# A change to a kernel

A Trainium2 kernel in raw Bass. Each change is traced through the code before it is run; then its result is given, and at the end why.

## The inputs

From the reference program:

~~~python
kernel_name = 'mk_cond_seq_d2_seqx_r8_99d3f7'
~~~

The reference program's inputs, by name, type and shape:

~~~text
x: float32 [8, 256, 128]
itok_B_34_63: int32 [8]
fside_Bx16xSxS_0: float32 [8, 16, 256, 256]
itok_B_0_15: int32 [8]
mask_Bx1xSxS_bk0: bool [8, 1, 256, 256]
L0_cond_W_ada: float32 [128, 256]
L0_cond_b_ada: float32 [256]
L0_cond_Wq: float32 [128, 128]
L0_cond_bq: float32 [128]
L0_cond_Wk: float32 [128, 128]
L0_cond_bk: float32 [128]
L0_cond_Wv: float32 [128, 128]
L0_cond_bv: float32 [128]
L0_cond_Wo: float32 [128, 128]
L0_cond_bo: float32 [128]
L0_cond_W1: float32 [128, 512]
L0_cond_b1: float32 [512]
L0_cond_W2: float32 [512, 128]
L0_cond_b2: float32 [128]
L0_cond_g2: float32 [128]
L0_cond_beta2: float32 [128]
L1_cond_down_W: float32 [32, 128]
L1_cond_down_b: float32 [32]
L1_cond_up_W: float32 [128, 32]
L1_cond_up_b: float32 [128]
L1_cond_expert_W: float32 [16, 32, 32]
L1_cond_expert_b: float32 [16, 32]
L1_cond_domain_emb: float32 [16, 32]
L1_cond_ln_gamma: float32 [128]
L1_cond_ln_beta: float32 [128]
~~~

## The kernel

This version passes the check below. Parts that the changes do not touch are left out, as marked.

~~~python
import concourse.bass as bass
from concourse import mybir
from contextlib import ExitStack
def cond_seq_kernel(nc, x, tstep, fside, domain, mask, wts, cols, rows, down, up, expert,
                    identf, identb, out):
    fp32 = mybir.dt.float32
    bf16 = mybir.dt.bfloat16
    i32 = mybir.dt.int32
    u8 = mybir.dt.uint8
    ALU = mybir.AluOpType
    ACT = mybir.ActivationFunctionType
    B, S, D = x.shape
    H = fside.shape[1]
    HD = D // H
    P = 128
    QT = S // P
    FF = 4
    A = down.shape[1]
    NE = 16
    G = 4
    NG = H // G
    QS = float(HD) ** -0.5
# ... lines 23 to 26 left out
    NPARTS = 3
    POOL_MASKED = (3, 7, 11, 15)
    AHEAD = 3
    KROWS = NPARTS * NPARTS * HD
    WHOLE = 8
    LAG = 4
    TAU1 = 6.28125
    TAU2 = 0.0019350051879882812
    TAU3 = 6.283185307179586 - TAU1 - TAU2
# ... lines 36 to 42 stand in the diff
            return ctx.enter_context(nc.sbuf_tensor(name, shape, dt))
        def sem(name):
            return ctx.enter_context(nc.semaphore(name))
        wts_sb = sb("wts_sb", [P, wts.shape[1]])
        WQ, WK, WV, WO = (wts_sb[:, i * D:(i + 1) * D] for i in range(4))
# ... lines 48 to 51 left out
        (BADA_S, BADA_H, BQ, BK, G2, BETA2, B2, FREQ, PHASE, ECOL, DOWNB, BO) = range(12)
        B1 = 12
        def col(i, n=1, p=P):
            return cols_sb[0:p, i:i + n]
        rows_sb = sb("rows_sb", [P, 3, D])
        down_sb = sb("down_sb", [P, P])
        up_sb = sb("up_sb", [A + 1, D])
# ... lines 59 to 65 left out
        z1 = sb("z1", [P, 2, QT, D])
        x1T = sb("x1T", [P, 2, S])
# ... lines 68 to 73 stand in the diff
        vaug = sb("vaug", [P, 2, QT, H, 32])
        mask_sb = sb("mask_sb", [P, 2, QT, S], u8)
        maskb = sb("maskb", [P, 2, QT, S], bf16)
        F = sb("F", [P, RING, G, QT, S])
# ... lines 78 to 92 left out
        x3T = sb("x3T", [P, B, S])
        hid = sb("hid", [P, B, S])
        adapter = sb("adapter", [P, B, D])
        expert_sb = hid[0:A + 1, :, :].rearrange("p b s -> p (b s)")[:, 0:expert.shape[1]]
        q_head = x3T
        head_rows = sb("head_rows", [P, H])
        head_scale = sb("head_scale", [P, H])
        head_bias = sb("head_bias", [P, H])
        emb = sb("emb", [P, 8, B])
        emb_i = sb("emb_i", [P, B], i32)
        dom_i = sb("dom_i", [A + 1, B], i32)
        dom = sb("dom", [A + 1, 6, B])
        ada = sb("ada", [P, 2, B])
        qbias = sb("qbias", [P, 1])
        wsel = sb("wsel", [A + 1, B, A + 1])
# ... lines 108 to 112 left out
        banks = [ctx.enter_context(nc.psum_tensor(f"bank{i}", [P, 512], fp32)) for i in range(8)]
        SB = banks[0:2]
        ZB = banks[2:4]
        CB = banks[4]
        MA, MB, MC = banks[5:8]
# ... lines 118 to 121 left out
        def ff_bank(c):
            return SB[1] if c == B - 1 else MA
        def ff_tiles(c):
            if c < B - 1:
                return u, th
            return (F[:, 0, 0:2, :, :].rearrange("p h t k -> p (h t) k"),
# ... lines 128 to 135 stand in the diff
            t_in dom_in ones_set adapter_pads head_set qbias_set q_head_ready
            emb_x emb_sin emb_exp emb_silu ada_mm ada_ready dom_ready wsel_mm wsel_ready adapter_mm adapter_ready
            exponent_set eps_added stats1 rstd1_ready z1_ready t1_done x1T_ready x1bT_ready qkp_done qk_ready
            rest_ready part2_ready parts_ready
            vp_done v_ready maskb_ready scores_done scores_read vec_centered act_centered pool_masked
            nan_ready turned probs_ready ctx_done ctxA_ready tc_done rsum_fixed rsum_inv
            ctxn_ready tc2_done ctxT_ready o_done x2_ready stats2 rstd2_ready z2_ready
# ... lines 143 to 146 left out
        sm = {n: sem(n) for n in names}
# ... lines 148 to 151 left out
        k_in = [sem(f"k_in{i}") for i in range(2)]
        parts_out = [sem(f"parts_out{i}") for i in range(2)]
# ... lines 154 to 172 left out
        def _(sp):
            def load_x(b):
                sp.dma_start(x_sb[:, b, :, :], x[b].rearrange("(t p) d -> p t d", p=P)).then_inc(x_in[b], 16)
            def load_mask(b):
                if b >= 2:
                    sp.wait_ge(sm["maskb_ready"], b - 1)
                sp.dma_start(mask_sb[:, b % 2, :, :],
                             mask[b, 0].rearrange("(t p) k -> p t k", p=P)).then_inc(mask_in[b % 2], 16)
            def load_bias(b, g):
                r = (b * NG + g) % RING
                if b >= 2:
                    sp.wait_ge(sm["turned"], H * (b - 2) + G * (g + 1))
                sp.dma_start(F[:, r, :, :, :],
                             fside[b, G * g:G * (g + 1)].rearrange("h (t p) k -> p h t k", p=P)
                             ).then_inc(f_in[r], 16)
            sp.dma_start(emb_i[:, :], tstep.rearrange("(o b) -> o b", o=1).to_broadcast([P, B])
                         ).then_inc(sm["t_in"], 16)
            sp.dma_start(cols_sb[:, :], cols).then_inc(sm["cols_in"], 16)
# ... lines 191 to 222 stand in the diff
                                 .rearrange("p h s -> p (h s)"),
                                 qparts_dram[b % 2].rearrange("i d h s -> (i d) (h s)")[:, h0 * S:H * S]
                                 ).then_inc(q_in[b % 2], 16)
                if b == 0:
# ... lines 227 to 243 stand in the diff
                    sp.wait_ge(sm["y_ready"], 1)
                elif q == 1:
                    sp.wait_ge(sm["y_shifted"], 1)
                else:
                    sp.wait_ge(sm["last_ready"], FINAL[q] + QT * nb)
                sp.dma_start(out[b0:b0 + nb].rearrange("b (t p) d -> p (b t) d", p=P),
                             y[:, b0:b0 + nb, :, :].rearrange("p b t d -> p (b t) d")
                             ).then_inc(sm["out_done"], 16)
            sp.wait_ge(sm["out_done"], 16 * len(GROUPS))
        @block.gpsimd
        def _(pool):
# ... lines 255 to 257 left out
            pool.memset(vaug[:, :, :, :, HD:HD + 1], 1.0).then_inc(sm["ones_set"], 1)
            def nan_fix(n):
# ... lines 260 to 262 left out
                pool.tensor_scalar(nanfix[:, n % 2, :, :], mx[:, n % 2, :, :], 2.0, 0.0,
# ... lines 264 to 276 stand in the diff
                pool.wait_ge(f_in[r], 16 * ((n * NG + h // G) // RING + 1))
                pool.wait_ge(sm["maskb_ready"], n + 1)
                z = F[:, r, h % G, :, :]
                pool.tensor_tensor(out=z, in0=z, in1=maskb[:, n % 2, :, :], op=ALU.add
                                   ).then_inc(sm["pool_masked"], 1)
            eps_added = [0]
            def rstd_of(dst, var, done):
                eps_added[0] += 1
                pool.tensor_scalar(dst, var, EPS, None, ALU.add).then_inc(sm["eps_added"], 1)
# ... lines 286 to 288 left out
            def rstd1_out(t0, t1):
                pool.wait_ge(sm["stats1"], 2 * t1)
                rstd_of(rstd1[:, t0:t1], mv1[:, t0:t1, 1], sm["rstd1_ready"])
# ... lines 292 to 307 left out
            def adapter_pads():
                pool.wait_ge(sm["ada_ready"], 2)
                pool.memset(adapter[:, :, :], 0.0).then_inc(sm["adapter_pads"], 1)
                pool.memset(down_sb[:, A:P], 0.0).then_inc(sm["adapter_pads"], 1)
                pool.wait_ge(sm["adapter_pads"], 2)
                pool.memset(wsel[A:A + 1, :, 0:A], 0.0).then_inc(sm["adapter_pads"], 1)
                pool.wait_ge(sm["adapter_pads"], 3)
                pool.memset(wsel[A:A + 1, :, A:A + 1], 1.0).then_inc(sm["adapter_pads"], 1)
                pool.wait_ge(sm["adapter_pads"], 4)
            def hid_pads(n):
                pool.wait_ge(sm["wsel_mm"], 1)
                pool.memset(hid[:, :, :], 0.0).then_inc(sm["adapter_pads"], 1)
                pool.wait_ge(sm["adapter_pads"], 5)
                pool.memset(hid[A:A + 1, :, :], 1.0).then_inc(sm["adapter_pads"], 1)
                pool.wait_ge(sm["adapter_pads"], 6)
            def gamma_beta(j):
# ... lines 324 to 328 left out
                pool.tensor_tensor(out=yt, in0=yt, in1=rows_sb[:, 2:3, :].to_broadcast([P, 2 * QT, D]),
                                   op=ALU.add).then_inc(sm["y_ready"], 1)
            table = {3: [(qk_rest_out, -1)],
                     6: [(lambda b: qk_part3(b, 1), -1), (lambda b: qk_part3(b, 0), -1)],
# ... lines 333 to 342 stand in the diff
                    if c is not None and h + AHEAD in POOL_MASKED:
                        mask_scores(c, h + AHEAD)
                    for f, back in table.get(h, []):
                        c = item(n, back)
                        if c is not None and (back != -1 or c > 1):
                            f(c)
                    for f, *args in drain.get((n, h), []):
# ... lines 350 to 358 left out
        def _(act):
            act.wait_ge(sm["emb_x"], 6)
            nc.scalar.activation(emb[:, 3, :], emb[:, 2, :], ACT.Sin).then_inc(sm["emb_sin"], 1)
            act.wait_ge(sm["emb_sin"], 1)
            nc.scalar.activation(emb[:, 4, :], emb[:, 3, :], ACT.Exp, scale=-1.0).then_inc(sm["emb_exp"], 1)
            act.wait_ge(sm["cols_in"], 16)
            nc.scalar.activation(qbias[:, :], col(BQ), ACT.Copy, scale=QS).then_inc(sm["qbias_set"], 1)
            def x1T_out(b):
                act.wait_ge(sm["t1_done"], b + 1)
# ... lines 368 to 374 stand in the diff
                if b >= 3:
                    act.wait_ge(sm["o_done"], b - 2)
                nc.scalar.activation(x1bT[:, b % 3, :], x1T[:, b % 2, :], ACT.Identity, bias=col(BO)
                                     ).then_inc(sm["x1bT_ready"], 1)
            def mask_bias(b):
# ... lines 380 to 382 left out
                    act.wait_ge(sm["pool_masked"], len(POOL_MASKED) * (b - 1))
# ... lines 384 to 405 stand in the diff
                act.wait_ge(sm["turned"], k + 1)
                if k >= NPT:
                    act.wait_ge(sm["ctx_done"], (k - NPT) // G + 1)
                nc.scalar.activation(PT[:, k % NPT, :, :], ZB[k % 2][:, :].rearrange("p (t q) -> p t q", t=QT),
                                     ACT.Exp, scale=(-1.0 if center_engine(h) == "act" else 1.0)
# ... lines 411 to 425 left out
            def ctxT_out(c):
# ... lines 427 to 429 left out
                nc.scalar.activation(ctxT[:, :], MB[:, 0:S], ACT.Copy).then_inc(sm["ctxT_ready"], 1)
# ... lines 431 to 442 left out
            def th_out(c, j):
# ... lines 444 to 447 left out
                nc.scalar.activation(tc[:, 2 * j:2 * j + 2, :], uc[:, 2 * j:2 * j + 2, :], ACT.Tanh,
                                     scale=0.851).then_inc(sm["th_ready"], 1)
# ... lines 450 to 459 left out
            def gelu(b):
                act.wait_ge(sm["hid_ready"], b + 1)
                nc.scalar.activation(hid[0:A, b, :], hid[0:A, b, :], ACT.Gelu).then_inc(sm["ghid_ready"], 1)
            def adapter_out(k):
                act.wait_ge(sm["adapter_mm"], k + 1)
                act.wait_ge(sm["adapter_pads"], 1)
                nc.scalar.activation(adapter[0:A + 1, 4 * k:4 * k + 4, :].rearrange("p b d -> p (b d)"),
                                     (MB, MC)[k][0:A + 1, :], ACT.Copy).then_inc(sm["adapter_ready"], 1)
            def norm3_out(j):
                act.wait_ge(sm["nmr_ready"], j + 1)
                for i in range(2 * QT * j, 2 * QT * (j + 1)):
                    t = i % (2 * QT)
                    nc.scalar.activation(y[:, i // QT, i % QT, :], UB[j][:, t * D:(t + 1) * D], ACT.Identity,
                                         bias=nmr3[:, i:i + 1], scale=rstd3[:, i:i + 1]
                                         ).then_inc(sm["y_norm"], 1)
            table = {0: [(x1T_out, -1)], 2: [(hT_out, 2), (qk_out, -1)],
                     6: [(lambda c: th_out(c, 0), 2)], 7: [(lambda c: th_out(c, 1), 2)],
# ... lines 477 to 491 stand in the diff
                    if c is not None and center_engine(at) == "act":
                        center(c, at)
                    t = turning(n, h)
                    if t is not None:
                        probs(*t)
                    w = using(n, h)
                    if w is not None and w[1] % 2 == 1:
# ... lines 499 to 505 stand in the diff
        @block.vector
        def _(dve):
            def stats1(t0, t1):
                for t in range(t0, t1):
                    if t % QT == 0:
                        dve.wait_ge(x_in[t // QT], 16)
                    nc.vector.bn_stats(st1[:, t, :], x_sb[:, t // QT, t % QT, :]).then_inc(sm["stats1"], 1)
                for t in range(t0, t1):
                    dve.wait_ge(sm["stats1"], t0 + t + 1)
                    nc.vector.bn_aggr(mv1[:, t, :], st1[:, t, :]).then_inc(sm["stats1"], 1)
            dve.wait_ge(sm["t_in"], 16)
            dve.wait_ge(sm["cols_in"], 16)
            nc.vector.tensor_copy(emb[:, 0, :], emb_i[:, :]).then_inc(sm["emb_x"], 1)
            dve.wait_ge(sm["emb_x"], 1)
            nc.vector.tensor_scalar(emb[:, 1, :], emb[:, 0, :], RESCALE / STEPS_T, None, ALU.mult
                                    ).then_inc(sm["emb_x"], 1)
            dve.wait_ge(sm["emb_x"], 2)
            nc.vector.tensor_scalar(emb[:, 0, :], emb[:, 1, :], col(FREQ), None, ALU.mult
                                    ).then_inc(sm["emb_x"], 1)
            dve.wait_ge(sm["emb_x"], 3)
# ... lines 526 to 536 left out
            nc.vector.tensor_scalar(emb[:, 1, :], col(PHASE).to_broadcast([P, B]), 6.283185307179586, None,
                                    ALU.mult).then_inc(sm["emb_x"], 1)
            dve.wait_ge(sm["emb_x"], 4)
            nc.vector.tensor_tensor(out=emb[:, 5, :], in0=emb[:, 0, :], in1=emb[:, 1, :], op=ALU.add
                                    ).then_inc(sm["emb_x"], 1)
            dve.wait_ge(sm["emb_x"], 5)
            nc.vector.tensor_scalar(emb[:, 2, :], emb[:, 5, :], 3.1415925, -3.1415925, ALU.min, ALU.max
                                    ).then_inc(sm["emb_x"], 1)
# ... lines 545 to 551 stand in the diff
                                                   rstd1[:, k:k + 1], ALU.subtract, ALU.mult)
                last.then_inc(sm["z1_ready"], 1)
            stats1(0, QT)
            dve.wait_ge(sm["emb_exp"], 1)
            link(nc.vector.tensor_scalar(emb[:, 5, :], emb[:, 4, :], 1.0, None, ALU.add))
# ... lines 557 to 567 stand in the diff
            dve.wait_ge(sm["head_set"], 1)
            dve.wait_ge(sm["qbias_set"], 1)
# ... lines 570 to 575 stand in the diff
                                        op=ALU.subtract).then_inc(sm["rest_ready"], 1)
                dve.wait_ge(sm["rest_ready"], k + 1)
                nc.vector.tensor_copy(parts[:, w, 1, :], qk_rest[:, w, :]).then_inc(sm["part2_ready"], 1)
# ... lines 579 to 585 stand in the diff
                dchain = [0]
                def dlink(ins):
                    dchain[0] += 1
                    ins.then_inc(sm["dom_ready"], 1)
                    dve.wait_ge(sm["dom_ready"], dchain[0])
                dlink(nc.vector.tensor_copy(dom[:, 0, :], dom_i[:, :]))
                dlink(nc.vector.tensor_scalar(dom[:, 1, :], dom[:, 0, :], 0.0, float(NE - 1), ALU.max, ALU.min))
                dlink(nc.vector.tensor_tensor(out=dom[:, 2, :], in0=dom[:, 0, :], in1=dom[:, 1, :],
                                              op=ALU.is_equal))
                dlink(nc.vector.tensor_scalar(dom[:, 3, :], dom[:, 1, :], col(ECOL, 1, E1), None, ALU.is_equal))
                dlink(nc.vector.tensor_tensor(out=dom[:, 4, :], in0=dom[:, 3, :], in1=dom[:, 2, :], op=ALU.mult))
                dlink(nc.vector.tensor_scalar(dom[A:E1, 4, :], dom[A:E1, 2, :], -1.0, 1.0, ALU.mult, ALU.add))
# ... lines 598 to 607 stand in the diff
                if h % G == 0:
                    dve.wait_ge(f_in[r], 16 * ((n * NG + h // G) // RING + 1))
# ... lines 610 to 613 left out
                for t in range(QT):
                    last = nc.vector.tensor_tensor_reduce(
                        out=F[:, r, h % G, t, :], in0=SB[h % 2][:, t * S:(t + 1) * S], in1=F[:, r, h % G, t, :],
                        scale=1.0, scalar=-3.4e38, op0=ALU.add, op1=ALU.max,
# ... lines 618 to 626 left out
            def v_out(b):
# ... lines 628 to 637 left out
                last.then_inc(sm["v_ready"], 1)
# ... lines 639 to 673 left out
            def u_out(c, j):
# ... lines 675 to 677 left out
                nc.vector.tensor_tensor(out=ff_tiles(c)[0][:, 2 * j:2 * j + 2, :],
                                        in0=(MB, MC)[j][:, :].rearrange("p (f s) -> p f s", f=2),
                                        in1=col(B1 + 2 * j, 2).unsqueeze(2).to_broadcast([P, 2, S]),
                                        op=ALU.add).then_inc(sm["u_ready"], 1)
            def halve_w2(n):
                dve.wait_ge(sm["w2_in"], 16)
                nc.vector.tensor_scalar(W2, W2, 0.5, None, ALU.mult).then_inc(sm["w2_halved"], 1)
            def g_out(c, j):
# ... lines 686 to 688 left out
                nc.vector.scalar_tensor_tensor(uu, tc[:, 2 * j:2 * j + 2, :], 1.0, uu, ALU.add, ALU.mult
# ... lines 690 to 696 stand in the diff
            def up_tile(q, i):
# ... lines 698 to 706 left out
            def scale_shift(q):
# ... lines 708 to 713 left out
                nc.vector.tensor_tensor(out=yt, in0=yt, in1=rows_sb[:, 2:3, :].to_broadcast([P, 2 * QT, D]),
                                        op=ALU.add).then_inc(sm["y_shifted"], 1)
# ... lines 716 to 721 left out
            def norm3_beta(q):
                dve.wait_ge(sm["rstd3_ready"], q + 1)
                for t, i in enumerate(group_tiles(q)):
                    dve.wait_ge(sm["last_step"], FINAL[q] + t + 1)
                    yt = y[:, i // QT, i % QT, :]
                    nc.vector.scalar_tensor_tensor(yt, yt, rstd3[:, i:i + 1], rows_sb[:, 2, :],
                                                   ALU.mult, ALU.add).then_inc(sm["last_ready"], 1)
            table = {0: [(norm2, 2)], 4: [(lambda c: u_out(c, 0), 2)],
                     5: [(qk_part2, -1)], 6: [(lambda c: u_out(c, 1), 2), (v_out, 0)],
# ... lines 731 to 740 stand in the diff
                              (norm3_gamma, 2), (norm3_beta, 2), (scale_shift, 1), (norm3_stats, 3),
                              (norm3_gamma, 3), (norm3_stats, 4), (norm3_gamma, 4), (norm3_beta, 3),
                              (norm3_beta, 4)]}
            for n in STEPS:
                for h in range(H):
                    c = item(n, 0)
                    if c is not None:
# ... lines 748 to 750 left out
                        if h == H - 1 and center_engine(h) == "vec":
# ... lines 752 to 759 stand in the diff
        @block.tensor
        def _(pe):
            mm = nc.tensor.matmul
            def turn(dst, src, start=True, stop=True):
                return mm(dst, src, idf[:, :], start=start, stop=stop, is_transpose=True)
            def turn_z1(b):
# ... lines 766 to 782 stand in the diff
                    last = mm(MA[:, t * D:(t + 1) * D], x1T[:, b % 2, t * P:(t + 1) * P], WV, start=True, stop=True)
                last.then_inc(sm["vp_done"], 1)
            def score(n, h):
                bank = SB[h % 2]
# ... lines 787 to 790 left out
                whole = n == 0 and h < WHOLE
                if whole:
                    pe.wait_ge(sm["q_head_ready"], h + 1)
# ... lines 794 to 800 stand in the diff
                if on_pe:
                    mm(bank[:, :], idb[:, :], maskb[:, n % 2, :, :].rearrange("p t s -> p (t s)"),
# ... lines 803 to 811 left out
            def turn_scores(c, h):
                k = H * c + h
                bank = ZB[k % 2]
# ... lines 815 to 823 left out
            def context(c, g):
                pe.wait_ge(sm["probs_ready"], H * c + G * (g + 1))
                if g == 0:
                    pe.wait_ge(sm["v_ready"], c + 1)
# ... lines 828 to 836 left out
            def turn_ctx(c):
                pe.wait_ge(sm["ctxA_ready"], 2 * (c + 1))
                if c == 0:
                    pe.wait_ge(sm["adapter_ready"], 2)
# ... lines 841 to 881 left out
            def ff2(c):
                if c == 0:
                    pe.wait_ge(sm["w2_halved"], 1)
                if c < B - 1:
                    pe.wait_ge(sm["v_ready"], min(c + 3, B))
                else:
                    pe.wait_ge(sm["ctxn_ready"], B)
                bank, uc = ff_bank(c), ff_tiles(c)[0]
# ... lines 890 to 896 left out
            def down_project(c):
# ... lines 898 to 901 left out
                mm(ff_bank(c)[:, S:2 * S], down_sb[:, :], x3T[:, c, :], start=True, stop=True).then_inc(sm["dn_done"], 1)
            pe.wait_ge(sm["w_in"], 16)
            pe.wait_ge(sm["emb_silu"], 8)
            mm(MC[:, 0:B], WADA[:, 0:D], emb[:, 7, :], start=True, stop=True)
            mm(MC[:, B:2 * B], WADA[:, D:2 * D], emb[:, 7, :], start=True, stop=True).then_inc(sm["ada_mm"], 1)
            turn_z1(0)
            project_qk(0)
# ... lines 909 to 924 stand in the diff
                    last = mm((MB, MC)[k][0:A + 1, (b % 4) * D:(b % 4 + 1) * D], wsel[:, b, :], up_sb[:, :],
                              start=True, stop=True)
                last.then_inc(sm["adapter_mm"], 1)
            def up_project(b):
                q = next(i for i, g in enumerate(GROUPS) if b in g)
                if b == 0:
                    pe.wait_ge(sm["adapter_ready"], 2)
# ... lines 932 to 941 left out
                for t in range(QT):
                    o = UB[q][:, (at * QT + t) * D:(at * QT + t + 1) * D]
                    mm(o, hid[:, b, t * P:(t + 1) * P], adapter[:, b, :], start=True, stop=False)
                    last = turn(o, x3T[:, b, t * P:(t + 1) * P], start=False, stop=True)
                if b == GROUPS[q][-1]:
                    last.then_inc(sm["up_done"], 1)
            table = {0: [(turn_z1, -1)], 2: [(turn_z2, 2), (project_qk, -1)], 4: [(lambda c: ff1(c, 0), 2)],
# ... lines 949 to 956 stand in the diff
                              (out_project, z), (up_project, 1), (up_project, 2), (up_project, 3),
                              (up_project, 4), (turn_z2, z), (up_project, 5), (ff1, z, 0), (ff1, z, 1),
                              (ff2, y2), (ff2, z), (down_project, y2), (down_project, z), (up_project, y2),
                              (up_project, z)]}
            for n in STEPS:
                for h in range(H):
# ... lines 963 to 966 left out
                    if t is not None:
                        turn_scores(*t)
                    w = using(n, h)
                    if w is not None:
# ... lines 971 to 978 stand in the diff
def kernel(**inputs):
# ... lines 980 to 987 left out
    B, S, D = a["x"].shape
    H = a["fside_Bx16xSxS_0"].shape[1]
    A = a["L1_cond_down_W"].shape[0]
    NE = a["L1_cond_expert_W"].shape[0]
    P, half = 128, D // 2
# ... lines 993 to 1007 left out
    expert = np.zeros((A + 1, A * A + 2 * A), f32)
# ... lines 1009 to 1012 left out
    up = np.concatenate([L1("up_W").T, L1("up_b")[None, :]], axis=0)
# ... lines 1014 to 1029 left out
~~~

## The check

Each version is built for the chip and then run in the instruction-level simulator with its race detector on. The run must end, and the outputs must be finite and agree with the reference within bounds. A version can fail by a data race, a semaphore race, a deadlock, NaN or inf, wrong values, a read of memory that it has not written, or a refusal by the build. The simulator fills memory that was never written with NaN and refuses most reads of bytes that still belong to an earlier tile.

## Change 1, to the kernel above

~~~diff
--- before.py
+++ after.py
@@ -36,7 +36,7 @@
     RESCALE, STEPS_T = 4000.0, 100.0
     ROUND = 12582912.0
     qparts_dram = nc.dram_tensor("qparts_dram", [2, NPARTS, HD, H, S], bf16).ap()
-    kparts_dram = nc.dram_tensor("kparts_dram", [2, NPARTS, NPARTS, HD, H, S], bf16).ap()
+    kparts_dram = nc.dram_tensor("kparts_dram", [2, 2 * NPARTS - 1, HD, H, S], bf16).ap()
     ctx = ExitStack()
     with ctx:
         def sb(name, shape, dt=fp32):
@@ -68,6 +68,7 @@
         x1bT = sb("x1bT", [P, 3, S])
         qkf = sb("qkf", [P, 2, S])
         parts = sb("parts", [P, 2, NPARTS, S], bf16)
+        parts_next = sb("parts_next", [P, 2, NPARTS, S], bf16)
         qk_rest = sb("qk_rest", [P, 2, S])
         qstack = sb("qstack", [P, 2, H, S], bf16)
         kstack = sb("kstack", [P, 2, H, S], bf16)
@@ -128,8 +129,14 @@
                     F[:, 0, 2:4, :, :].rearrange("p h t k -> p (h t) k"))
         def qk_exact(b):
             return u[:, 0:2, :] if b == 0 else qkf
+        def parts_of(b):
+            return parts_next if b == 1 else parts
+        def z1T_of(b):
+            return MC[:, 0:S] if b == 1 else MA[:, 0:S]
+        def k_bank(b):
+            return MC[:, S:2 * S] if b == 1 else MA[:, S:2 * S]
         def q_bank(b):
-            return MB if b == 0 else MA
+            return (MB[:, 0:S], MB[:, S:2 * S])[b] if b < 2 else MA[:, 0:S]
         def turned_ctx_banks(c):
             return SB if c == B - 1 else (MB, MC)
         names = """w_in w2_in w2_halved cols_in rows_in down_in up_in expert_in idf_in idb_in
@@ -191,32 +198,37 @@
             load_x(0)
             sp.dma_start(wts_sb[:, :6 * D], wts[:, :6 * D]).then_inc(sm["w_in"], 16)
             sp.dma_start(idf[:, :], identf).then_inc(sm["idf_in"], 16)
+            load_x(1)
             load_mask(0)
             sp.dma_start(idb[:, :], identb).then_inc(sm["idb_in"], 16)
+            load_bias(0, 0)
             sp.dma_start(dom_i[:, :], domain.rearrange("(o b) -> o b", o=1).to_broadcast([A + 1, B])
                          ).then_inc(sm["dom_in"], 16)
-            load_bias(0, 0)
-            load_x(1)
             load_bias(0, 1)
             load_bias(0, 2)
             for b in range(B):
                 if b >= 1:
                     load_mask(b)
+                if b >= 2:
                     load_bias(b, 0)
                 sp.wait_ge(sm["parts_ready"], 2 * b + 1)
-                for i in range(NPARTS):
-                    sp.dma_start(kparts_dram[b % 2, :, i].rearrange("j d h s -> (d h) j s"),
-                                 parts[:, 1, :, :]).then_inc(parts_out[1], 16)
+                for i, n in ((0, NPARTS), (NPARTS, NPARTS - 1)):
+                    sp.dma_start(kparts_dram[b % 2, i:i + n].rearrange("j d h s -> (d h) j s"),
+                                 parts_of(b)[:, 1, 0:n, :]).then_inc(parts_out[1], 16)
                 sp.wait_ge(sm["parts_ready"], 2 * b + 2)
                 sp.dma_start(qparts_dram[b % 2].rearrange("i d h s -> (d h) i s"),
-                             parts[:, 0, :, :]).then_inc(parts_out[0], 16)
+                             parts_of(b)[:, 0, :, :]).then_inc(parts_out[0], 16)
+                if b == 1:
+                    load_bias(1, 0)
                 if b >= 2:
                     sp.wait_ge(sm["scores_done"], H * (b - 1))
                 h0 = WHOLE if b == 0 else 0
-                sp.wait_ge(parts_out[1], 16 * NPARTS * (b + 1))
-                sp.dma_start(kstack[0:KROWS, b % 2, h0:H, :].rearrange("p h s -> p (h s)"),
-                             kparts_dram[b % 2].rearrange("j i d h s -> (j i d) (h s)")[:, h0 * S:H * S]
-                             ).then_inc(k_in[b % 2], 16)
+                sp.wait_ge(parts_out[1], 16 * 2 * (b + 1))
+                for i in range(NPARTS):
+                    sp.dma_start(kstack[i * NPARTS * HD:(i + 1) * NPARTS * HD, b % 2, h0:H, :]
+                                 .rearrange("p h s -> p (h s)"),
+                                 kparts_dram[b % 2, i:i + NPARTS].rearrange("j d h s -> (j d) (h s)")[:, h0 * S:H * S]
+                                 ).then_inc(k_in[b % 2], 16)
                 sp.wait_ge(parts_out[0], 16 * (b + 1))
                 for j in range(NPARTS):
                     sp.dma_start(qstack[j * NPARTS * HD:(j + 1) * NPARTS * HD, b % 2, h0:H, :]
@@ -227,17 +239,17 @@
                     sp.dma_start(rows_sb[:, :, :], rows.rearrange("(o r) d -> o r d", o=1).to_broadcast([P, 3, D])
                                  ).then_inc(sm["rows_in"], 16)
                     load_x(2)
+                if b == 1:
+                    load_x(3)
+                    sp.dma_start(expert_sb, expert).then_inc(sm["expert_in"], 16)
+                    sp.dma_start(up_sb[:, :], up).then_inc(sm["up_in"], 16)
                 for g in range(3 if b == 0 else 1, NG):
                     load_bias(b, g)
-                if b == 0:
-                    load_x(3)
-                    sp.dma_start(expert_sb, expert).then_inc(sm["expert_in"], 16)
                 if b == 1:
                     for i in range(4, B):
                         load_x(i)
                     sp.dma_start(wts_sb[:, 6 * D:], wts[:, 6 * D:]).then_inc(sm["w2_in"], 16)
                     sp.dma_start(down_sb[:, 0:A], down).then_inc(sm["down_in"], 16)
-                    sp.dma_start(up_sb[:, :], up).then_inc(sm["up_in"], 16)
             for q in (0, 2, 1, 3, 4):
                 b0, nb = GROUPS[q][0], len(GROUPS[q])
                 if q == 0:
@@ -264,13 +276,13 @@
                                    ALU.mult, ALU.mult).then_inc(sm["nan_ready"], 1)
             def qk_rest_out(b):
                 pool.wait_ge(sm["qk_ready"], 4 * (b + 1))
-                if b >= 1:
-                    pool.wait_ge(sm["part2_ready"], b + 1)
-                pool.tensor_tensor(out=qk_rest[:, :, :], in0=qkf[:, :, :], in1=parts[:, :, 0, :],
+                if b == 1:
+                    pool.wait_ge(sm["parts_ready"], 2)
+                pool.tensor_tensor(out=qk_rest[:, :, :], in0=qkf[:, :, :], in1=parts_of(b)[:, :, 0, :],
                                    op=ALU.subtract).then_inc(sm["rest_ready"], 1)
             def qk_part3(b, w):
                 pool.wait_ge(sm["part2_ready"], b + 2)
-                pool.tensor_tensor(out=parts[:, w, 2, :], in0=qk_rest[:, w, :], in1=parts[:, w, 1, :],
+                pool.tensor_tensor(out=parts_of(b)[:, w, 2, :], in0=qk_rest[:, w, :], in1=parts_of(b)[:, w, 1, :],
                                    op=ALU.subtract).then_inc(sm["parts_ready"], 1)
             def mask_scores(n, h):
                 r = (n * NG + h // G) % RING
@@ -333,10 +345,11 @@
                      14: [(rstd2_out, 1)], 15: [(nan_fix, 0)]}
             pool.wait_ge(sm["exponent_set"], 1)
             rstd1_out(0, QT)
+            rstd1_out(QT, 2 * QT)
             adapter_pads()
-            rstd1_out(QT, 2 * QT)
-            drain = {(0, 3): [(qk_rest_out, 1)], (0, 4): [(qk_part3, 1, 1), (qk_part3, 1, 0)],
-                     (0, 10): [(rstd1_out, 2 * QT, 4 * QT)], (1, 10): [(hid_pads, 1)], (1, 12): [(rstd1_out, 4 * QT, B * QT)]}
+            drain = {(0, 0): [(qk_rest_out, 1)], (0, 2): [(qk_part3, 1, 1), (qk_part3, 1, 0)],
+                     (0, 10): [(rstd1_out, 2 * QT, 3 * QT)], (1, 6): [(rstd1_out, 3 * QT, 4 * QT)],
+                     (1, 10): [(hid_pads, 1)], (1, 12): [(rstd1_out, 4 * QT, B * QT)]}
             for n in range(-1, B):
                 for h in range(H):
                     c = item(n, 0)
@@ -368,7 +381,7 @@
                 act.wait_ge(sm["ada_ready"], 2)
                 if b >= 2:
                     act.wait_ge(sm["vp_done"], b - 1)
-                nc.scalar.activation(x1T[:, b % 2, :], MA[:, 0:S], ACT.Identity, bias=ada[:, 1, b:b + 1],
+                nc.scalar.activation(x1T[:, b % 2, :], z1T_of(b), ACT.Identity, bias=ada[:, 1, b:b + 1],
                                      scale=ada[:, 0, b:b + 1]).then_inc(sm["x1T_ready"], 1)
             def residual_out(b):
                 act.wait_ge(sm["x1T_ready"], b + 1)
@@ -384,22 +397,28 @@
                 nc.scalar.activation(maskb[:, b % 2, :, :], mask_sb[:, b % 2, :, :], ACT.Copy,
                                      scale=MASKED).then_inc(sm["maskb_ready"], 1)
             def qk_out(b):
-                if b >= 1:
-                    act.wait_ge(sm["qkp_done"], 2 * b + 2)
+                act.wait_ge(sm["qkp_done"], 2 * b + 2)
+                if b >= 2:
                     act.wait_ge(sm["rest_ready"], b + 1)
                     act.wait_ge(parts_out[0], 16 * b)
-                    act.wait_ge(parts_out[1], 16 * NPARTS * b)
-                for w, src, bias, scale in ((1, MA[:, S:2 * S], col(BK), 1.0),
-                                            (0, q_bank(b)[:, 0:S], qbias[:, :], QS)):
-                    if b == 0:
-                        act.wait_ge(sm["qkp_done"], 2 - w)
-                    for dst in (qk_exact(b)[:, w, :], parts[:, w, 0, :]):
-                        nc.scalar.activation(dst, src, ACT.Identity, bias=bias, scale=scale
-                                             ).then_inc(sm["qk_ready"], 1)
-            def q_heads(b):
+                    act.wait_ge(parts_out[1], 16 * 2 * b)
+                for w in (1, 0):
+                    qk_exact_out(b, w)
+                    qk_part1_out(b, w)
+            def qk_from(b, w, dst):
+                src, bias, scale = ((k_bank(b), col(BK), 1.0) if w else (q_bank(b), qbias[:, :], QS))
+                nc.scalar.activation(dst, src, ACT.Identity, bias=bias, scale=scale).then_inc(sm["qk_ready"], 1)
+            def qk_exact_out(b, w):
+                if b == 0:
+                    act.wait_ge(sm["qkp_done"], 2 - w)
+                qk_from(b, w, qk_exact(b)[:, w, :])
+            def qk_part1_out(b, w):
+                qk_from(b, w, parts_of(b)[:, w, 0, :])
+            def q_heads(b, h0, h1):
                 act.wait_ge(sm["head_set"], 3)
-                for h in range(WHOLE):
-                    nc.scalar.activation(q_head[:, h, :], q_bank(b)[:, 0:S], ACT.Identity, bias=head_bias[:, h:h + 1],
+                act.wait_ge(sm["qkp_done"], 2)
+                for h in range(h0, h1):
+                    nc.scalar.activation(q_head[:, h, :], q_bank(b), ACT.Identity, bias=head_bias[:, h:h + 1],
                                          scale=head_scale[:, h:h + 1]).then_inc(sm["q_head_ready"], 1)
             def probs(c, h):
                 k = H * c + h
@@ -477,15 +496,25 @@
                      5: [(residual_out, -1)], 9: [(mask_bias, -1)], 10: [(x3_out, 2), (ctxT_out, 1)],
                      12: [(x2_out, 1)], 13: [(hid_out, 2)]}
             y2, z = B - 2, B - 1
-            drain = {(-1, 3): [(q_heads, 0)],
-                     (0, 2): [(x1T_out, 1)], (0, 3): [(qk_out, 1)],
-                     (1, 4): [(adapter_out, 0), (adapter_out, 1)],
+            drain = {(1, 4): [(adapter_out, 0), (adapter_out, 1)],
                      (B, 3): [(hT_out, y2)],
                      (B, 5): [(gelu, 0), (th_out, y2, 0), (gelu, 1), (ctxT_out, z), (th_out, y2, 1), (gelu, 2),
                               (x2_out, z), (gelu, 3), (gelu, 4), (gelu, 5), (hT_out, z), (norm3_out, 0),
                               (th_out, z, 0), (th_out, z, 1), (norm3_out, 1), (x3_out, y2), (x3_out, z),
                               (hid_out, y2), (gelu, y2), (hid_out, z), (gelu, z)]}
             mask_bias(0)
+            x1T_out(0)
+            qk_exact_out(0, 1)
+            q_heads(0, 0, 1)
+            qk_part1_out(0, 1)
+            q_heads(0, 1, 2)
+            qk_exact_out(0, 0)
+            qk_part1_out(0, 0)
+            q_heads(0, 2, 3)
+            x1T_out(1)
+            q_heads(0, 3, 5)
+            qk_out(1)
+            q_heads(0, 5, WHOLE)
             for n in STEPS:
                 for h in range(H):
                     c, at = item((H * n + h - 1) // H, 0), (h - 1) % H
@@ -499,7 +528,8 @@
                         ctxA_out(w[0], w[1] // 2)
                     for f, back in table.get(h, []) if n < B else []:
                         c = item(n, back)
-                        if c is not None and not (f is mask_bias and c == 0) and not (f in (x1T_out, qk_out) and c == 1):
+                        if c is not None and not (f is mask_bias and c == 0) and not (
+                                f in (x1T_out, qk_out) and c < 2):
                             f(c)
                     for f, *args in drain.get((n, h), []):
                         f(*args)
@@ -545,7 +575,7 @@
             def norm1(b):
                 if b >= 2:
                     dve.wait_ge(sm["t1_done"], b - 1)
-                dve.wait_ge(sm["rstd1_ready"], b + 1 if b < 3 else 3 if b == 3 else 4)
+                dve.wait_ge(sm["rstd1_ready"], min(b, 4) + 1)
                 for t in range(QT):
                     k = b * QT + t
                     last = nc.vector.tensor_scalar(z1[:, b % 2, t, :], x_sb[:, b, t, :], mv1[:, k, 0:1],
@@ -557,11 +587,6 @@
             link(nc.vector.reciprocal(emb[:, 6, :], emb[:, 5, :]))
             link(nc.vector.tensor_tensor(out=emb[:, 7, :], in0=emb[:, 3, :], in1=emb[:, 6, :], op=ALU.mult))
             norm1(0)
-            dve.wait_ge(sm["ada_mm"], 1)
-            nc.vector.tensor_scalar(ada[:, 0, :], MC[:, 0:B], col(BADA_S), 1.0, ALU.add, ALU.add
-                                    ).then_inc(sm["ada_ready"], 1)
-            nc.vector.tensor_scalar(ada[:, 1, :], MC[:, B:2 * B], col(BADA_H), None, ALU.add
-                                    ).then_inc(sm["ada_ready"], 1)
             dve.wait_ge(sm["idf_in"], 16)
             nc.vector.tensor_reduce(head_rows[:, :], idf[:, :].rearrange("p (d h) -> p h d", h=H),
                                     mybir.AxisListType.X, ALU.add).then_inc(sm["head_set"], 1)
@@ -570,6 +595,13 @@
             nc.vector.tensor_scalar(head_scale[:, :], head_rows[:, :], QS, None, ALU.mult).then_inc(sm["head_set"], 1)
             nc.vector.tensor_scalar(head_bias[:, :], head_rows[:, :], qbias[:, 0:1], None, ALU.mult
                                     ).then_inc(sm["head_set"], 1)
+            dve.wait_ge(sm["ada_mm"], 1)
+            nc.vector.tensor_scalar(ada[:, 0, :], MC[:, 0:B], col(BADA_S), 1.0, ALU.add, ALU.add
+                                    ).then_inc(sm["ada_ready"], 1)
+            nc.vector.tensor_scalar(ada[:, 1, :], MC[:, B:2 * B], col(BADA_H), None, ALU.add
+                                    ).then_inc(sm["ada_ready"], 1)
+            stats1(QT, 2 * QT)
+            norm1(1)
             for k, w in enumerate((1, 0)):
                 dve.wait_ge(sm["qk_ready"], 2 * (k + 1))
                 nc.vector.tensor_tensor(out=qk_rest[:, w, :], in0=qk_exact(0)[:, w, :], in1=parts[:, w, 0, :],
@@ -579,7 +611,6 @@
                 dve.wait_ge(sm["part2_ready"], k + 1)
                 nc.vector.tensor_tensor(out=parts[:, w, 2, :], in0=qk_rest[:, w, :], in1=parts[:, w, 1, :],
                                         op=ALU.subtract).then_inc(sm["parts_ready"], 1)
-            stats1(QT, 2 * QT)
             def domains(n):
                 dve.wait_ge(sm["dom_in"], 16)
                 E1 = A + 1
@@ -598,10 +629,11 @@
                 assert dchain[0] == 6
             def wsel_out(n):
                 dve.wait_ge(sm["wsel_mm"], 1)
-                nc.vector.tensor_copy(wsel[0:A, :, 0:A].rearrange("o b a -> o a b"),
-                                      MC[0:A, 0:A * B].rearrange("o (a b) -> o a b", b=B)
-                                      ).then_inc(sm["wsel_ready"], 1)
-                nc.vector.tensor_copy(wsel[0:A, :, A], MC[0:A, A * B:A * B + B]).then_inc(sm["wsel_ready"], 1)
+                for j in range(G):
+                    nc.vector.tensor_copy(wsel[0:A, :, 0:A].rearrange("o b (k j) -> o k b j", j=G)[:, :, :, j],
+                                          MC[A * j:A * (j + 1), 0:A // G * B].rearrange("o (k b) -> o k b", b=B)
+                                          ).then_inc(sm["wsel_ready"], 1)
+                nc.vector.tensor_copy(wsel[0:A, :, A], MC[0:A, A // G * B:A // G * B + B]).then_inc(sm["wsel_ready"], 1)
             def scores(n, h):
                 r = (n * NG + h // G) % RING
                 dve.wait_ge(sm["scores_done"], H * n + h + 1)
@@ -690,7 +722,7 @@
                                                ).then_inc(sm["g_ready"], 1)
             def qk_part2(b):
                 dve.wait_ge(sm["rest_ready"], b + 2)
-                nc.vector.tensor_copy(parts[:, :, 1, :], qk_rest[:, :, :]).then_inc(sm["part2_ready"], 1)
+                nc.vector.tensor_copy(parts_of(b)[:, :, 1, :], qk_rest[:, :, :]).then_inc(sm["part2_ready"], 1)
             def group_tiles(q):
                 k0 = QT * GROUPS[q][0]
                 return range(k0, k0 + QT * len(GROUPS[q]))
@@ -731,10 +763,10 @@
                      7: [(lambda c: g_out(c, 0), 2)], 8: [(lambda c: g_out(c, 1), 2)],
                      9: [(norm_ctx, 1)], 12: [(norm1, -2)], 13: [(stats2, 1)]}
             y2, z = B - 2, B - 1
-            drain = {(0, 1): [(norm1, 1)], (0, 3): [(domains, 0)], (0, 5): [(qk_part2, 1)], (0, 7): [(v_out, 0)],
-                     (0, 9): [(stats1, 2 * QT, 4 * QT)], (0, 13): [(wsel_out, 0)],
-                     (1, 8): [(stats1, 4 * QT, 6 * QT)], (1, 10): [(stats1, 6 * QT, B * QT)],
-                     (1, 14): [(halve_w2, 0)],
+            drain = {(0, 2): [(qk_part2, 1)], (0, 5): [(domains, 0)],
+                     (0, 9): [(stats1, 2 * QT, 3 * QT)], (0, 15): [(wsel_out, 0)],
+                     (1, 5): [(stats1, 3 * QT, 4 * QT)], (1, 8): [(stats1, 4 * QT, 6 * QT)],
+                     (1, 10): [(stats1, 6 * QT, B * QT)], (2, 1): [(halve_w2, 0)],
                      (B, 0): [(norm2, y2), (u_out, y2, 0), (norm_ctx, z), (u_out, y2, 1), (g_out, y2, 0),
                               (g_out, y2, 1), (stats2, z), (norm3_stats, 0), (norm2, z), (norm3_stats, 1),
                               (norm3_stats, 2), (u_out, z, 0), (u_out, z, 1), (g_out, z, 0), (g_out, z, 1),
@@ -752,8 +784,7 @@
                             center(c, h)
                     for f, back in table.get(h, []) if n < B else []:
                         c = item(n, back)
-                        if c is not None and not (f is qk_part2 and c < 2) and not (f is norm1 and c == 1) and not (
-                                f is v_out and c == 0):
+                        if c is not None and not (f is qk_part2 and c < 2) and not (f is norm1 and c == 1):
                             f(c)
                     for f, *args in drain.get((n, h), []):
                         f(*args)
@@ -766,17 +797,19 @@
                 pe.wait_ge(sm["z1_ready"], b + 1)
                 if b == 0:
                     pe.wait_ge(sm["idf_in"], 16)
+                if b == 1:
+                    pe.wait_ge(sm["ada_ready"], 2)
                 if b >= 2:
                     pe.wait_ge(sm["v_ready"], b - 1)
                 if b >= 4:
                     pe.wait_ge(sm["hid_ready"], b - 3)
                 for t in range(QT):
-                    last = turn(MA[:, t * P:(t + 1) * P], z1[:, b % 2, t, :])
+                    last = turn(z1T_of(b)[:, t * P:(t + 1) * P], z1[:, b % 2, t, :])
                 last.then_inc(sm["t1_done"], 1)
             def project_qk(b):
                 pe.wait_ge(sm["x1T_ready"], b + 1)
-                mm(MA[:, S:2 * S], WK, x1T[:, b % 2, :], start=True, stop=True).then_inc(sm["qkp_done"], 1)
-                mm(q_bank(b)[:, 0:S], WQ, x1T[:, b % 2, :], start=True, stop=True).then_inc(sm["qkp_done"], 1)
+                mm(k_bank(b), WK, x1T[:, b % 2, :], start=True, stop=True).then_inc(sm["qkp_done"], 1)
+                mm(q_bank(b), WQ, x1T[:, b % 2, :], start=True, stop=True).then_inc(sm["qkp_done"], 1)
             def project_v(b):
                 pe.wait_ge(sm["qk_ready"], 4 * min(b + 2, B))
                 for t in range(QT):
@@ -794,7 +827,7 @@
                     pe.wait_ge(sm["qk_ready"], 1)
                 if h == (WHOLE if n == 0 else 0):
                     pe.wait_ge(q_in[n % 2], 16 * NPARTS * (n // 2 + 1))
-                    pe.wait_ge(k_in[n % 2], 16 * (n // 2 + 1))
+                    pe.wait_ge(k_in[n % 2], 16 * NPARTS * (n // 2 + 1))
                 if H * n + h >= 2:
                     pe.wait_ge(sm["scores_read"], H * n + h - 1)
                 on_pe = h not in POOL_MASKED
@@ -909,16 +942,17 @@
             def expert_weights(n):
                 pe.wait_ge(sm["expert_in"], 16)
                 pe.wait_ge(sm["dom_ready"], 6)
-                pe.wait_ge(sm["ada_ready"], 2)
-                for a in range(A):
-                    mm(MC[0:A, a * B:(a + 1) * B], expert_sb[:, 0:A * A].rearrange("e (o a) -> e o a", a=A)[:, :, a],
-                       dom[:, 4, :], start=True, stop=True)
-                mm(MC[0:A, A * B:A * B + B], expert_sb[:, A * A:A * A + A], dom[:, 4, :], start=True, stop=False)
-                mm(MC[0:A, A * B:A * B + B], expert_sb[:, A * A + A:A * A + 2 * A], dom[:, 3, :],
+                pe.wait_ge(sm["qk_ready"], 8)
+                w = expert_sb[:, 0:A * A].rearrange("e (o k j) -> e k j o", o=A, j=G)
+                for k in range(A // G):
+                    mm(MC[:, k * B:(k + 1) * B], w[:, k, :, :], dom[:, 4, :], start=True, stop=True)
+                o = MC[0:A, A // G * B:A // G * B + B]
+                mm(o, expert_sb[:, A * A:A * A + A], dom[:, 4, :], start=True, stop=False)
+                mm(o, expert_sb[:, A * A + A:A * A + 2 * A], dom[:, 3, :],
                    start=False, stop=True).then_inc(sm["wsel_mm"], 1)
             def adapter_weights(k):
                 if k == 0:
-                    pe.wait_ge(sm["wsel_ready"], 2)
+                    pe.wait_ge(sm["wsel_ready"], G + 1)
                     pe.wait_ge(sm["adapter_pads"], 4)
                     pe.wait_ge(sm["up_in"], 16)
                 for b in range(4 * k, 4 * k + 4):
@@ -949,8 +983,7 @@
                      5: [(lambda c: ff1(c, 1), 2), (project_v, 0)], 8: [(turn_ctx, 1)],
                      10: [(ff2, 2), (turn_ctxn, 1)], 12: [(out_project, 1)], 13: [(down_project, 2)]}
             y2, z = B - 2, B - 1
-            drain = {(0, 2): [(turn_z1, 1)], (0, 3): [(project_qk, 1)], (0, 6): [(project_v, 0)],
-                     (0, 11): [(expert_weights, 0)],
+            drain = {(0, 0): [(turn_z1, 1)], (0, 1): [(project_qk, 1)], (0, 14): [(expert_weights, 0)],
                      (1, 3): [(adapter_weights, 0), (adapter_weights, 1)],
                      (B, 3): [(turn_z2, y2)],
                      (B, 5): [(ff1, y2, 0), (turn_ctx, z), (ff1, y2, 1), (turn_ctxn, z), (up_project, 0),
@@ -971,8 +1004,7 @@
                         context(*w)
                     for f, back in table.get(h, []) if n < B else []:
                         c = item(n, back)
-                        if c is not None and not (f in (turn_z1, project_qk) and c < 2) and not (
-                                f is project_v and c == 0):
+                        if c is not None and not (f in (turn_z1, project_qk) and c < 2):
                             f(c)
                     for f, *args in drain.get((n, h), []):
                         f(*args)
~~~

### Trace

1. The hunks in order.
 - `kparts_dram` becomes five slots; `parts_next` is added.
 - `z1T_of`, `k_bank` and `q_bank` move batch 1 to MC[0:S], MC[S:2S] and MB[S:2S].
 - SP: load order, two k stores, three kstack loads, a later expert load, an earlier up load.
 - Pool: `qk_rest_out` wait, `parts_of`, split rstd1, earlier drains.
 - ACT: `qk_out` split, `q_heads(b, h0, h1)`, a new pre-loop sequence with `x1T_out(1)` and `qk_out(1)` among the head copies.
 - DVE: ada after the head rows, `stats1`/`norm1(1)` before the loop, `wsel_out` in G+1 copies, drains moved.
 - PE: `turn_z1` wait on `ada_ready`, bank helpers, k_in count, `expert_weights` in 128-column matmuls, drains moved.

2. Sizes: scores fill QT*S = 512 columns with QT = S/128, so S = 256 and QT = 2. `load_bias` and KROWS fit H = 16, HD = 8 and D = 128, giving KROWS = 72. The new `wsel_out` needs A*G = 128 partitions, so A = 32. `parts_next` adds 2*3*256*2 = 3072 bytes per partition; the total cannot be formed because allocations are left out.

3. K layout: slots 0..2 hold parts 0,1,2 and slots 3,4 hold parts 0,1. Block i loads slots i..i+2, so row (i,j) holds k part (i+j)%3 against q part j. All nine pairs occur once. `parts_out[1]` gains 32 per batch and is awaited at 32*(b+1). `k_in` gains 48, matching `16 * NPARTS * (n // 2 + 1)`. The last block covers rows 48..71. Closed.

4. Does the parts handover hold? For b=0 DVE raises rest_ready to 2, part2_ready to 2 and parts_ready to 2. Pool's `qk_rest_out(1)` waits parts_ready 2 before overwriting `qk_rest`, then raises rest_ready to 3. `qk_part2(1)` waits 3, and `qk_part3(1, ...)` waits part2_ready 3. For b=2 the removed part2_ready wait is covered by Pool's own earlier `qk_part3(1)`, which waited for 3. ACT's `qk_out(2)` waits rest_ready 3, parts_out[0] 32 and parts_out[1] 64 before reusing `parts` and `qkf`. In b=1, `parts_next` part 0 comes from ACT, part 1 from DVE and part 2 from Pool, all before SP's waits of 3 and 4. Closed.

5. stats1 counts: in call (2QT,3QT), t=4 waits 4+4+1 = 9, which is eight earlier increments plus one. rstd1_ready now takes values 1..5; `min(b, 4) + 1` asks 3 for b=2 and 4 for b=3. DVE (1,5) and Pool (1,6) precede `norm1(3)` at (1,12). Closed.

6. Can the start deadlock? ACT's `x1T_out(1)` needs PE `turn_z1(1)` at (0,0), whose `score(0,0)` needs q_head_ready 1 and qk_ready 1, both earlier on ACT. `turn_z1(1)` needs z1_ready 2, from DVE's pre-loop `norm1(1)`; its rstd1_ready 2 comes from Pool before `adapter_pads`. ACT's `qk_out(1)` needs qkp_done 4 from PE at (0,1), whose `score(0,1)` needs only head 1. SP reaches the expert load after parts_ready 4, which needs nothing from PE beyond (0,1). No cycle is visible.

7. Expert weights: `w[:, k, :, :]` is [33, 4, 32], giving output row j*32+o, column k*8+b. `wsel_out` reads partitions 32j..32j+31 and writes a = 4k+j. The bias column stands at 64..71. All of wsel[0:A] is written; G+1 = 5 increments match the wait. MC's former readers are finished by `qk_ready` 8, and the single increment comes from the last matmul, which the Trainium skill's tensor page says completes in order. Closed.

8. MC for batch 1: `turn_z1(1)` waits `ada_ready` 2, so DVE has left MC. `project_qk(1)` writes MC[S:2S] after x1T_ready 2, when ACT has read MC[0:S]. Closed.

9. MB for batches 0 and 1: could PE write MB[S:2S] while ACT reads MB[0:S]? The ACT order is
 `x1T_out(1)`, `q_heads(0, 3, 5)`, `qk_out(1)`, `q_heads(0, 5, WHOLE)`.
 `q_heads` reads `q_bank(b)`, for b=0 MB[:,0:256]. On PE, `project_qk(1)` at (0,1) waits only `pe.wait_ge(sm["x1T_ready"], b + 1)`, that is 2, raised by `x1T_out(1)` before heads 3 and 4 are copied. Its second matmul writes `q_bank(1)` = MB[:,256:512], the same bank and all four quadrants. PE's latest head wait was `score(0,1)`, q_head_ready 2. Heads 3 and 4 would raise it to 4 and 5, for which PE has not waited.

10. Does anything else order that pair? K's matmul, into MC, precedes Q's on PE, but that only delays the write and is no wait on ACT. ACT's wait for qkp_done 4 stands in `qk_out(1)`, after heads 3 and 4. Heads 5..7 come after that wait, so they are safe. Columns are disjoint, so this is no byte overlap. The Trainium skill's PSUM page says PE writing and ACT reading one bank × quadrant at the same time is a collision even at disjoint columns, and asks for a guard by bank. The two reads and the write are unordered in the printed lines.

11. Did the old version share this? There `q_bank(1)` was MA, while heads read MB, so no. `qk_out(b >= 1)` waited for both projections when both lay in MA. The old arrangement kept the two engines apart by bank; the new one does not for this pair.

12. Remaining places: `project_v(0)` in MA waits qk_ready 8, covering `k_bank(0)` and z1T(0). `adapter_weights` writes MB at (1,3), after the scores waited for all eight heads and `expert_weights` for qk_ready 8. `load_bias(1, 0)` is issued once, after the batch 1 stores. `halve_w2` at (2,1) precedes `ff2(0)` at (2,10). All close.

13. Forecast: arithmetic, counts and start order hold. The fault met first is the unordered MB access at (0,1): ACT copies heads 3 and 4 while PE may write batch 1's q into the same bank. A detector that goes by bank reports it; one that goes by bytes alone would let it through, which is the remaining doubt.

Verdict before the run: it fails with a data race (chance of passing: 36 in 100).

### Result

The version was refused by the build.

~~~text
AssertionError: matmul: the stationary operand (lhsT) lowers to [[2048, 33], [1, 4], [32, 32]], which must be a [K, M] pattern with exactly one free dimension (got 3 dims including the partition dim); slice or rearrange lhsT so its free dims merge (the compiler back end: "RHS AP can only have one free dimension")
  line 1059, in kernel: cond_seq_kernel(nc, *args)
  line 791, in cond_seq_kernel: @block.tensor
  line 1010, in _: f(*args)
  line 948, in expert_weights: mm(MC[:, k * B:(k + 1) * B], w[:, k, :, :], dom[:, 4, :], start=True, stop=True)
~~~

## Trying a fix

The message names the eight matmuls that step 7 closed. `expert_sb` holds each row as (o k j), with o at step 32, k at step 4 and j at step 1. For one k, `w[:, k, :, :]` therefore takes j as [1, 4] and o as [32, 32] behind the partition dim [2048, 33]. Four elements of step 1 do not run on into a step of 32, so the two free dims cannot merge, and lhsT admits one. The change's line `w = ... "e (o k j) -> e k j o"` set this off; the old `[:, :, a]` had only the step of 32. Swapping j and o would not merge them either. A repair that keeps `wsel_out` and the 128-column matmuls must keep output row 32j+o and lay 128 weights at one step. Packing `expert` on the host as (k j o) supplies that; the 32 bias columns per block stay put. The bias matmuls already take plain slices.

~~~diff
--- before.py
+++ after.py
@@ -944,7 +944,7 @@
                 pe.wait_ge(sm["dom_ready"], 6)
                 pe.wait_ge(sm["qk_ready"], 8)
-                w = expert_sb[:, 0:A * A].rearrange("e (o k j) -> e k j o", o=A, j=G)
+                w = expert_sb[:, 0:A * A].rearrange("e (k m) -> e k m", m=A * G)
                 for k in range(A // G):
-                    mm(MC[:, k * B:(k + 1) * B], w[:, k, :, :], dom[:, 4, :], start=True, stop=True)
+                    mm(MC[:, k * B:(k + 1) * B], w[:, k, :], dom[:, 4, :], start=True, stop=True)
                 o = MC[0:A, A // G * B:A // G * B + B]
                 mm(o, expert_sb[:, A * A:A * A + A], dom[:, 4, :], start=True, stop=False)
@@ -1043,4 +1043,5 @@
     expert[:NE, A * A:A * A + A] = L1("expert_b")
     expert[:NE, A * A + A:] = L1("domain_emb")
+    expert[:, 0:A * A] = expert[:, 0:A * A].reshape(A + 1, A, A // 4, 4).transpose(0, 2, 3, 1).reshape(A + 1, A * A)
     up = np.concatenate([L1("up_W").T, L1("up_b")[None, :]], axis=0)
     arrays = {
~~~

Each block of 128 columns now has step 1, and its column 32j+o holds the same weight as before, so counts, sizes and `wsel_out` stay. The left-out host lines likely finish `expert` before `up` is formed; otherwise values go wrong. The larger risk is the unordered MB access of step 9, which the refusal hid and which remains: a detector that goes by bank would report it. Chance of passing: 62 in 100.

The patched version failed with a data race.

~~~text
PsumBankConflict: PSUM bank conflict (core 0): PE WRITE(bank6) and the earlier Activation READ(bank6) both use PSUM bank 6, partitions 0-31, and nothing orders them: the earlier instruction is Activation instruction #15 and engine PE is only synchronized with Activation instructions through #13. Two engines may not access one 2048-byte PSUM bank within the same 32-partition quadrant at the same time, reads included and whether or not their bytes overlap (here partitions 0-127 on Activation and 0-127 on PE): the bank is one single-ported RAM per partition and the hardware does not arbitrate. On trn2 the NEFF runs to completion and NRT reports TRAINIUM_NC_ERROR_TYPE_PSUM_COLLISION (NRT_EXEC_COMPLETED_WITH_ERR, code 1004), a colliding read can return corrupted data and a colliding Activation or DVE write is mostly dropped; measured for every pairing of a PE write, an Activation read or write and a DVE read or write in one block, clean across quadrants and across banks. Order the two with a semaphore wait, or put them on different banks. (neuron-cc's scheduler fences such pairs, in a pas
~~~

### A second try, on top of the first

The refusal is gone, and the MB fault it hid, which step 9 found, now shows. `banks[5:8]` makes bank6 MB. Counted from 1, ACT issues `Sin`, `Exp`, `qbias`, `mask_bias(0)` and `x1T_out(0)` as 1 to 5. K's exact copy, head 0, K's part and head 1 are 6 to 9, then Q's two copies, head 2 and `x1T_out(1)` are 10 to 13, and heads 3 and 4 are 14 and 15. PE's wait for `x1T_ready` 2 reaches only #13, yet `project_qk(1)` then writes MB[S:2S] while #15 may read MB[0:S]. The change's `q_bank` put both batches in MB. Q's matmul must wait for `q_head_ready` 5. Heads 5 to 7 already follow ACT's wait for `qkp_done` 4. K's matmul writes MC and needs no such wait, so the wait stands between the two.

~~~diff
--- before.py
+++ after.py
@@ -810,4 +810,6 @@
                 pe.wait_ge(sm["x1T_ready"], b + 1)
                 mm(k_bank(b), WK, x1T[:, b % 2, :], start=True, stop=True).then_inc(sm["qkp_done"], 1)
+                if b == 1:
+                    pe.wait_ge(sm["q_head_ready"], 5)
                 mm(q_bank(b), WQ, x1T[:, b % 2, :], start=True, stop=True).then_inc(sm["qkp_done"], 1)
             def project_v(b):
~~~

The wait covers ACT's copies #14 and #15 and, by ACT's order, every earlier read of MB. It adds no cycle: head 4 needs only `head_set` 3 and `qkp_done` 2, both met before. The sixth head comes after ACT's wait for `qkp_done` 4, so its increment is ordered after this wait. MA and MC handovers look closed; a later fault in left-out lines, or the host packing's values, remains possible. Chance of passing: 82 in 100.

The patched version passed the check.

The run confirms values, counts and order in the simulator; the patched version was not run on a chip. The patch cures both faults. The host packing keeps the 128-column matmuls; its place rested on a guess at left-out lines. The wait for `q_head_ready` 5 gives up the overlap of batch 1's Q projection with head copies 3 and 4. Moving `q_heads(0, 3, 5)` after `qk_out(1)` on ACT would also order the pair.

## Why change 1 failed

The build's message gives the rule that decides the refusal: a stationary operand may have exactly one free dimension. The second argument of `mm` is that operand. Before the change, `[:, :, a]` left one.

The second fault comes under the rule of the Trainium skill's PSUM page: two engines may not access one bank in the same quadrant at once, even at disjoint columns. Before the change `q_bank(1)` lay in MA, while the head copies read MB.

On a chip. The build refuses this version, so no program exists and nothing reaches a chip.

The trace in hindsight. Step 7 went wrong. It wrote that `w[:, k, :, :]` "is [33, 4, 32], giving output row j*32+o" and closed on the output mapping, without asking whether the stationary operand may carry two free dimensions. The new operand shape was visible before the run.

Step 13 put the MB access first. A refusal while building precedes any simulated access, so that ranking fails. Steps 9 and 10 hold all the same: once the build went through, the run reported that pair, which also settles the doubt of step 13, since the detector goes by bank.

Step 6 said that `parts_ready` 4 needs nothing from PE beyond (0,1). It rests on `qk_part2(1)`, which DVE's drain holds at (0, 2). If the left-out lines of that loop call `scores(0, 2)` first, as its order suggests, DVE waits there for `scores_done` 3, which PE raises with `score(0, 2)`. That score needs only the third head copy, which ACT issues before `x1T_out(1)`, and a `scores_read` count of 1, so the extra dependency closes no cycle. The patched version makes Q's matmul wait for heads 3 and 4.

To carry over. When a change regroups a matmul's stationary operand with `rearrange`, write out its [step, count] pairs and check that the free dimensions merge into one, before checking where the results land.
